# A change to a kernel

A Trainium2 kernel in raw Bass. Each change is traced through the code before it is run; then its result is given, and at the end why.

## The inputs

From the reference program:

~~~python
kernel_name = 'mk_perceiver_d2_seqx_r8_da69f1'
~~~

The reference program's inputs, by name, type and shape:

~~~text
x: float32 [2, 128, 128]
ctx_1024: float32 [2, 2048, 128]
mask_Bx1xSxS2_ff0: float32 [2, 1, 128, 2048]
L0_xattn_wq: float32 [128, 16, 8]
L0_xattn_wk: float32 [128, 16, 8]
L0_xattn_wv: float32 [128, 16, 8]
L0_xattn_wo: float32 [16, 8, 128]
L0_attn_W_dq: float32 [64, 128]
L0_attn_W_uq: float32 [128, 64]
L0_attn_W_dkv: float32 [64, 128]
L0_attn_W_uk: float32 [128, 64]
L0_attn_W_uv: float32 [128, 64]
L0_attn_W_o: float32 [128, 128]
L0_ffn_W: float32 [8, 128, 128]
L0_ffn_b: float32 [8, 128]
L0_ffn_logits: float32 [8]
L0_ffn_u: float32 [8]
L1_xattn_Wq: float32 [128, 128]
L1_xattn_Wk: float32 [128, 128]
L1_xattn_Wv: float32 [128, 128]
L1_xattn_Wo: float32 [128, 128]
L1_xattn_bo: float32 [128]
L1_attn_attn_w: float32 [384, 128]
L1_attn_attn_b: float32 [384]
L1_attn_out_w: float32 [128, 128]
L1_attn_out_b: float32 [128]
L1_ffn_router_weight: float32 [16, 128]
L1_ffn_e_bias: float32 [16]
L1_ffn_gate_w: float32 [16, 64, 128]
L1_ffn_up_w: float32 [16, 64, 128]
L1_ffn_down_w: float32 [16, 128, 64]
L1_ffn_sh_gate_w: float32 [128, 128]
L1_ffn_sh_up_w: float32 [128, 128]
L1_ffn_sh_down_w: float32 [128, 128]
~~~

## The kernel

This version passes the check below. Parts that the changes do not touch are left out, as marked.

~~~python
from contextlib import ExitStack
import numpy as np
import concourse.bass as bass
from concourse import mybir
F32 = mybir.dt.float32
BF16 = mybir.dt.bfloat16
U16 = mybir.dt.uint16
U32 = mybir.dt.uint32
I32 = mybir.dt.int32
ALU = mybir.AluOpType
ACT = mybir.ActivationFunctionType
AX = mybir.AxisListType
P = 128
B = 2
H = 16
HD = P // H
SK = 2048
NP = H // 2
NN = NP * B
KB = SK // P
PARTS = 3
SLOTS = [(0, 0), (0, 1), (0, 2), (1, 0), (1, 1), (2, 0)]
K_TIMES = [sum(kp == part for kp, _ in SLOTS) for part in range(PARTS)]
K_LOADS = 2 * PARTS
K_BASE = [sum(K_TIMES[:part]) * HD for part in range(PARTS)]
HR = len(SLOTS) * HD
HOFF = 64
VW = HD + 1
VP = 32
Q_BANK = (0, 1, 4, 5)
WARM = 36
EARLY_BANK = ((2, 3, 6, 7), (2, 3, 2, 3))
V_BANK = ((2, 3, 6, 7, 4, 5, 7, 4), (7, 6, 7, 6, 4, 5, 7, 4))
V_EARLY = (3, 4)
K_LATE = (1, 4)
U = 4
E = 16
FB = E * 64 // P
FB1 = FB + 1
GROUPS = 4
SCALE = float(HD) ** -0.5
BIG = 3.0e38
BIGHALF = 2.0e38
EPS = 1e-5
ROUTED_SCALE = 2.5
PK_A = dict(x=0, wk0=256, ident=384, wq0=512, wv0=640, wo0=768)
PK_A1_W = 512
PK_A_W = 896
PK_B = dict(wk1=0, wv1=128, wq1=256, wo1=384, w_oT=512, w_uv=640, w_uk=704, aq=768, ak=896, av=1024,
            aoT=1152, router=1280, hsel=1296, qsel=1300, sel_o=1304, bq=1322, bk=1323,
            fill=1324, nfill=1325, upper=1326)
PK_B_W = 1454
PK_C = dict(w_dq=0, w_uqT=128, w_dkv=256)
PK_C_W = 384
PK_R = dict(u=0, logits=8, bo1=16, bv=144, bout=272, ebias=400, ones=416)
PK_R_W = 544
PK_M = dict(gate=0, up=1152, down=2304)
PK_M_W = 3456
K1_BANK = (0, 1, 2, 3)
S_BANK = ((4, 5, 6, 7), (0, 1, 2, 3))
PV_BANK = (4, 0)
BACK_BANK = (5, 1)
SUF_BANK = 6
def perceiver_kernel(nc, packA, packB, packC, packR, packM, ffnW, ffnb, mask, ctxT, selq_d, rep_d, cm_d, out):
    with ExitStack() as ctx:
        def sb(name, shape, dt=F32):
            return ctx.enter_context(nc.sbuf_tensor(name, shape, dt))
        sems = {}
        def S(name):
            if name not in sems:
                sems[name] = ctx.enter_context(nc.semaphore(name))
            return sems[name]
        bank = ctx.enter_context(nc.psum_tensor("bank", [P, 8, 512], F32))
        kscr = nc.dram_tensor("k_scratch", (2, B, PARTS, H, HD, SK), BF16, kind="Internal").ap()
        wA = sb("wA", [P, PK_A_W])
        wB = sb("wB", [P, PK_B_W])
        wC = sb("wC", [64, PK_C_W])
        wR = sb("wR", [1, PK_R_W])
        wM = sb("wM", [P, PK_M_W])
        ctxT_s = sb("ctxT_s", [P, B * SK])
        mask_s = sb("mask_s", [P, B, SK])
        selq = sb("selq", [P, 2 * PARTS * P], BF16)
        rep = sb("rep", [PARTS * E, FB * P], BF16)
        ident_b = sb("ident_b", [P, P], BF16)
        cm = sb("cm", [P, 2, 4, P], BF16)
        kparts = sb("kparts", [P, PARTS, B * SK], BF16)
        k_rest = [sb(f"k_rest{i}", [P, 512]) for i in range(4)]
        v_all = [sb(f"v_all{l}", [P, B, KB, H, VW]) for l in range(2)]
        kpair = [sb(f"kpair{i}", [P, SK], BF16) for i in range(U)]
        q_rows = sb("q_rows", [P, NP, B * P], BF16)
        q_rest = sb("q_rest", [P, B * P])
        q_parts = sb("q_parts", [P, PARTS, B * P], BF16)
        q_exp = [sb(f"q_exp{i}", [P, P], BF16) for i in range(2)]
        mx = [sb(f"mx{i}", [P, 4, 2]) for i in range(2)]
        negm = [sb(f"negm{i}", [P, 2]) for i in range(2)]
        m_rows = [sb(f"m_rows{i}", [P, P], BF16) for i in range(2)]
        probs = sb("probs", [P, 4, 512])
        o_sb = [sb(f"o_sb{i}", [P, P]) for i in range(2)]
        o_rec = sb("o_rec", [P, B, H])
        onorm = sb("onorm", [P, B, P])
        oT = sb("oT", [P, B * P])
        x = wA[:, 0:B * P].rearrange("p (b d) -> p b d", b=B)
        st = sb("st", [P, B, 6])
        mv = sb("mv", [P, B, 2])
        ve = sb("ve", [P, B])
        mhalf = sb("mhalf", [P, B])
        y0 = sb("y0", [P, B])
        yt = sb("yt", [P, B])
        rstd = sb("rstd", [P, B])
        xn = sb("xn", [P, B, P])
        xnT = sb("xnT", [P, B * P])
        dead_v = v_all[0][:, :, :, :, :].rearrange("p b k h w -> p (b k h w)")
        kexp = dead_v[:, 0:B * 4 * P].rearrange("p (b j k) -> p b j k", b=B, j=4)
        qexp = dead_v[:, B * 4 * P + B * H * VP:2 * B * 4 * P + B * H * VP].rearrange("p (b g q) -> p b g q", b=B, g=4)
        v32 = dead_v[:, B * 4 * P:B * 4 * P + B * H * VP].rearrange("p (b h w) -> p b h w", b=B, h=H)
        s_sb = sb("s_sb", [P, 2 * 4, 512])
        wide = mask_s[:, :, :].rearrange("p b (w n) -> p (b w) n", n=512)
        o_flat = wide[:, 4:6, :]
        q_s = sb("q_s", [P, B, P])
        k_s = sb("k_s", [P, B, P])
        bq_s = sb("bq_s", [P, 1])
# ... lines 122 to 148 left out
        r_v8 = sb("r_v8", [P, B, 8])
        r_top = sb("r_top", [P, B, 8])
        r_top4 = sb("r_top4", [P, B, 8])
        r_mr = sb("r_mr", [P, B, 8])
        r_gm = sb("r_gm", [P, B, 8])
        r_msk = sb("r_msk", [P, B, E])
        r_mr2 = sb("r_mr2", [P, B, E])
        r_sum = sb("r_sum", [P, B])
        comb = sb("comb", [P, B, E])
        comb_rest = sb("comb_rest", [P, B, E])
        comb_parts = sb("comb_parts", [P, B, PARTS, E], BF16)
        combT = sb("combT", [PARTS * E, B * P], BF16)
        f_t = s_sb[:, :, :].rearrange("p w n -> p (w n)")[:, 0:FB1 * 256].rearrange("p (f t) -> p f t", t=256)
        f_h = dead_v[:, 0:FB1 * 256].rearrange("p (f t) -> p f t", t=256)
        f_a = kpair[0][:, :].bitcast(F32)[:, 0:512].rearrange("p (i t) -> p i t", i=2)
        f_c = wide[:, 0:4, :].rearrange("p w (i t) -> p (w i) t", t=256)
        def A_(k, w=P):
            return wA[:, PK_A[k]:PK_A[k] + w]
        def B_(k, w=P):
            return wB[:, PK_B[k]:PK_B[k] + w]
        def C_(k):
            return wC[:, PK_C[k]:PK_C[k] + P]
        def R_(k, w=P):
            return wR[0:1, PK_R[k]:PK_R[k] + w]
        ident = A_("ident")
        ones_row = R_("ones")
        sel_o = B_("sel_o", 18)
        WK = [A_("wk0"), B_("wk1")]
        WV = [A_("wv0"), B_("wv1")]
        WQ = [A_("wq0"), B_("wq1")]
        WO = [A_("wo0"), B_("wo1")]
        def heads_ps(b):
            return bank[:, 7 - b, 256:256 + H * 9].rearrange("p (h c) -> p h c", c=9)
        def s_max_of(b):
            v = s_neg[:, b, :].rearrange("p (j r) -> p j r", j=4)[:, :, 0:P]
            return v.rearrange("p j (g r) -> p g j r", r=32)[:, :, :, 0]
        def r_bank(k):
            return 2 if k % 2 else 7
        def k_bank(l, c):
            return K1_BANK[c] if l else 4 + c
        def load_head(eng, l, p, b, u, a):
            for kp in range(PARTS):
                times = K_TIMES[kp]
                row = a * HOFF + K_BASE[kp]
                src = kscr[l, b, kp, p * 2 + a:p * 2 + a + 1, :, :].rearrange("h d t -> (h d) t")
                src = src.unsqueeze(1).to_broadcast([HD, times, SK])
                eng.dma_start(kpair[u][row:row + times * HD, :], src).then_inc(S(f"k_loaded{u}"), 16)
        block = ctx.enter_context(nc.Block())
        @block.sync
        def _(sp):
            sp.dma_start(wA[:, 0:PK_A1_W], packA[:, 0:PK_A1_W]).then_inc(S("in_A"), 16)
            sp.dma_start(ctxT_s[:, 0:1024], ctxT[:, 0:1024]).then_inc(S("in_ctx0"), 16)
            sp.dma_start(wA[:, PK_A1_W:PK_A_W], packA[:, PK_A1_W:PK_A_W]).then_inc(S("in_A2"), 16)
            sp.dma_start(ctxT_s[:, 1024:2048], ctxT[:, 1024:2048]).then_inc(S("in_ctx1"), 16)
            sp.dma_start(selq[:, :].bitcast(U16), selq_d).then_inc(S("in_selq"), 16)
            for c in range(2, 4):
                sp.dma_start(ctxT_s[:, c * 1024:(c + 1) * 1024], ctxT[:, c * 1024:(c + 1) * 1024]) \
                    .then_inc(S(f"in_ctx{c}"), 16)
            for b in range(B):
                sp.dma_start(mask_s[:, b, :], mask[b, 0, :, :]).then_inc(S(f"in_mask{b}"), 16)
            def store_k(l, b, half):
                sp.wait_ge(S("k_low"), 8 * l + 4 * b + 2 * half + 2)
                t = half * SK // 2
                for kp in range(PARTS):
                    sp.dma_start(kscr[l, b, kp, :, :, t:t + SK // 2],
                                 kparts[:, kp, b * SK + t:b * SK + t + SK // 2]).then_inc(S(f"k_stored{b}"), 16)
            def load_k(l, p, b, u):
                for a in range(2):
                    load_head(sp, l, p, b, u, a)
            def cross_k(l, n):
                if n % NP == 0:
                    sp.wait_ge(S(f"k_stored{n // NP}"), 16 * 2 * PARTS * (l + 1))
                if l or n >= U:
                    sp.wait_ge(S("b_done"), 8 * (NN * l + n - U + 1))
                load_k(l, n % NP, n // NP, n % U)
            for half in range(2):
                store_k(0, 0, half)
            sp.wait_ge(S("k_stored0"), 16 * 2 * PARTS)
            sp.wait_ge(S("k_ones"), U)
            load_head(sp, 0, 0, 0, 0, 0)
            for n in range(1, 3):
                cross_k(0, n)
            sp.dma_start(wB[:, :], packB).then_inc(S("in_B"), 16)
            for n in range(3, 6):
                cross_k(0, n)
            for half in range(2):
                store_k(0, 1, half)
                cross_k(0, 6 + half)
            sp.dma_start(biases[:, :, :].rearrange("p k d -> p (k d)"),
                         packR[0:1, PK_R["bo1"]:PK_R["bo1"] + 3 * P].to_broadcast([P, 3 * P])).then_inc(S("in_bias"), 16)
            sp.dma_start(wC[:, :], packC).then_inc(S("in_C"), 16)
            for n in range(8, NN):
                cross_k(0, n)
            sp.dma_start(wM[:, :], packM).then_inc(S("in_M"), 16)
            sp.dma_start(rep[:, :].bitcast(U16), rep_d).then_inc(S("in_M"), 16)
            sp.dma_start(cm[:, :, :, :].rearrange("p t c k -> p (t c k)").bitcast(U16), cm_d).then_inc(S("in_M"), 16)
            sp.wait_ge(S("idx"), 1)
            idx = sp.value_load(gidx[0:1, 0:1], min_val=0, max_val=7)
            sp.dma_start(wsel[:, :], ffnW[bass.ds(idx, 1), :, :]).then_inc(S("in_sel"), 16)
            sp.dma_start(bsel[:, :], ffnb[bass.ds(idx, 1), :].to_broadcast([P, P])).then_inc(S("in_sel"), 16)
            for half in range(2):
                store_k(1, 0, half)
            for n in range(6):
                cross_k(1, n)
            for half in range(2):
                store_k(1, 1, half)
                cross_k(1, 6 + half)
            for n in range(8, NN):
                cross_k(1, n)
            sp.wait_ge(S("y_ready"), 2)
            sp.dma_start(out.rearrange("b t d -> t b d"), x).then_inc(S("out_done"), 16)
            sp.wait_ge(S("out_done"), 16)
        @block.gpsimd
        def _(pool):
            pool.memset(mhalf[:, :], -0.5).then_inc(S("mhalf"), 1)
            two_ones = float(np.array([0x3F80, 0x3F80], np.uint16).view(np.float32)[0])
            for i in range(U):
                pool.memset(kpair[i][:, :].bitcast(F32), two_ones).then_inc(S("k_ones"), 1)
            def norm(ph):
                pool.wait_ge(S(f"{ph}_var"), 1)
                pool.tensor_tensor(y0[:, :], ve[:, :], mhalf[:, :], ALU.pow).then_inc(S(f"{ph}_y0"), 1)
            def prep_k(l, c):
                pool.wait_ge(S("k_mid"), 4 * l + c + 1)
                cols = slice(c * 512, (c + 1) * 512)
                pool.tensor_tensor(kparts[:, 2, cols], k_rest[c][:, :], kparts[:, 1, cols], ALU.subtract) \
                    .then_inc(S("k_low"), 1)
            def split_k(l, i):
                cols = slice((4 + i) * 512, (5 + i) * 512)
                done = 3 * (4 * l + i)
                pool.wait_ge(S("k_staged"), 4 * l + i + 1)
                pool.wait_ge(S("k_low"), 8 * l + 4 + i)
                if l and i == 0:
                    pool.wait_ge(S("k_stored1"), 16 * 2 * PARTS)
                pool.tensor_copy(kparts[:, 0, cols], s_sb[:, i, :]).then_inc(S("k_pool"), 1)
                pool.wait_ge(S("k_pool"), done + 1)
                pool.tensor_tensor(k_rest[i][:, :], s_sb[:, i, :], kparts[:, 0, cols], ALU.subtract) \
                    .then_inc(S("k_pool"), 1)
                pool.wait_ge(S("k_pool"), done + 2)
                pool.tensor_copy(kparts[:, 1, cols], k_rest[i][:, :]).then_inc(S("k_pool"), 1)
                pool.wait_ge(S("k_pool"), done + 3)
                pool.tensor_tensor(kparts[:, 2, cols], k_rest[i][:, :], kparts[:, 1, cols], ALU.subtract) \
                    .then_inc(S("k_low"), 1)
            def cross(l):
                g0 = NN * l
                for i in range(4 - K_LATE[l]):
                    split_k(l, i)
                for n in range(NN):
                    g = g0 + n
                    m3 = m_rows[n % 2][:, :].rearrange("q (a r) -> q a r", a=2)
                    pool.wait_ge(S("neg_done"), g + 1)
                    if g >= 2:
                        pool.wait_ge(S("qe_rows"), g - 1)
                    pool.tensor_copy(m3[:, :, HR], negm[n % 2][:, :]).then_inc(S("m_high"), 1)
                    pool.wait_ge(S("m_high"), g + 1)
                    pool.tensor_tensor(m3[:, :, HR + 1], negm[n % 2][:, :], m3[:, :, HR], ALU.subtract) \
                        .then_inc(S("m_rows"), 1)
                    if n < K_LATE[l]:
                        split_k(l, 4 - K_LATE[l] + n)
            def self_attention(l):
                if l:
                    pool.wait_ge(S("v32"), 2)
                    pool.wait_ge(S("in_bias"), 16)
                    v = v32[:, :, :, 0:HD]
                    bias = biases[:, 1, :].rearrange("p (h d) -> p h d", h=H).unsqueeze(1)
                    pool.tensor_tensor(v, v, bias.to_broadcast([P, B, H, HD]), ALU.add).then_inc(S("v_biased"), 1)
                pool.wait_ge(S("q_s"), l + 1)
                for b in range(B):
                    pool.tensor_tensor(qexp[:, b, :, :], q_s[:, b, :].unsqueeze(1).to_broadcast([P, 4, P]),
                                       B_("hsel", 4).unsqueeze(2).to_broadcast([P, 4, P]), ALU.mult) \
                        .then_inc(S("qexp"), 1)
            pool.wait_ge(S("mhalf"), 1)
# ... lines 320 to 331 left out
            pool.wait_ge(S("v32_zero"), 1)
            pool.memset(v32[:, :, :, HD:HD + 1], 1.0).then_inc(S("v32_ones"), 1)
            norm("n1")
            self_attention(0)
# ... lines 336 to 346 left out
        def _(act):
            act.dma_start(wR[:, :], packR).then_inc(S("in_R"), 16)
            chain = [0]
            def link(ins):
                chain[0] += 1
                ins.then_inc(S("act_link"), 1)
                act.wait_ge(S("act_link"), chain[0])
            def copy(dst, src, scale=1.0):
                return act.activation(dst, src, ACT.Copy, scale=scale)
            def prep_k(l, c):
                act.wait_ge(S("k_proj"), 4 * l + c + 1)
                if l and c == 0:
                    act.wait_ge(S("k_stored0"), 16 * 2 * PARTS)
                copy(kparts[:, 0, c * 512:(c + 1) * 512], bank[:, k_bank(l, c), :]).then_inc(S("k_high"), 1)
            def stage_k(l, i):
                act.wait_ge(S("k_ramp"), 4 * l + i + 1)
                copy(s_sb[:, i, :], bank[:, EARLY_BANK[l][i], :]).then_inc(S("k_staged"), 1)
            def prep_v(l, c):
                act.wait_ge(S("v_proj"), 8 * l + c + 1)
                copy(v_all[l][:, c // 4, c % 4 * 4:c % 4 * 4 + 4, :, 0:HD],
                     bank[:, V_BANK[l][c], :].rearrange("p (k h d) -> p k h d", k=4, h=H)).then_inc(S("v_copied"), 1)
            def norm(ph):
                act.wait_ge(S(f"{ph}_xnTp"), 1)
                copy(xnT[:, :], bank[:, 0, 0:256]).then_inc(S(f"{ph}_xnT"), 1)
            def query(l):
                act.wait_ge(S("q_proj"), l + 1)
                copy(q_parts[:, 0, :], bank[:, 1, 0:256], SCALE).then_inc(S("q_high"), 1)
            def put_rows(l, k):
                act.wait_ge(S("q_placed"), l + 1)
                copy(q_rows[:, 2 * k:2 * k + 2, :], bank[:, Q_BANK[k], :].rearrange("p (i q) -> p i q", i=2)) \
                    .then_inc(S("q_rows"), 1)
            def cross(l):
                g0 = NN * l
                def put_qe(n):
                    act.wait_ge(S("qe_rows"), g0 + n + 1)
                    copy(q_exp[n % 2][:, :], bank[:, 6, 0:P]).then_inc(S("qe_put"), 1)
                def take_o(n):
                    act.wait_ge(S("pv_done"), 4 * (g0 + n + 1))
                    copy(o_sb[n % 2][:, :], bank[:, 7, 0:P]).then_inc(S("o_taken"), 1)
                def exp_unit(n, j):
                    act.wait_ge(S("b_done"), 8 * (g0 + n) + j + 1)
                    if j % 2 == 0 and 4 * (g0 + n) + j // 2 >= 2:
                        act.wait_ge(S("pv_done"), 4 * (g0 + n) + j // 2 - 1)
                    act.activation(probs[:, j % 4, :], bank[:, 4 + j % 2, :], ACT.Exp).then_inc(S("exp_done"), 1)
                k1_after = {(14, 7): 0, (15, 2): 1, (15, 4): 2, (15, 6): 3}
                if l:
                    for k in range(2):
                        put_rows(l, k)
                else:
                    act.wait_ge(S("gum_sum"), 1)
                    act.activation(gum[:, 33:34], gum[:, 32:33], ACT.Ln).then_inc(S("gum_lse"), 1)
                    act.wait_ge(S("gum_lse"), 1)
                    act.activation(gum[:, 62:63], gum[:, 33:34], ACT.Exp, scale=-1.0)
                for c in range(V_EARLY[l], 8):
                    prep_v(l, c)
                put_qe(0)
                for n in range(NN):
                    for j in range(8):
                        exp_unit(n, j)
                        if j == 1 and n:
                            take_o(n - 1)
                        if j == 5 and n + 1 < NN:
                            put_qe(n + 1)
                        if l == 0 and (n, j) in k1_after:
                            prep_k(1, k1_after[n, j])
                take_o(NN - 1)
                act.wait_ge(S("oT_p"), l + 1)
                copy(oT[:, :], bank[:, 0, 0:256]).then_inc(S("oT"), 1)
            def self_attention(l):
# ... lines 416 to 423 left out
                    copy(k_s[:, :, :], wide_k).then_inc(S("k_s"), 1)
                    copy(q_s[:, :, :], wide_q, SCALE).then_inc(S("q_s"), 1)
                act.wait_ge(S("v_self"), l + 1)
                act.wait_ge(S("v32_ones"), 1)
                copy(v32[:, :, :, 0:HD], bank[:, 3, 0:256].rearrange("p (b h d) -> p b h d", b=B, d=HD)) \
                    .then_inc(S("v32"), 1)
                def exp_fill(b):
                    act.wait_ge(S("s_neg"), 2 * l + b + 1)
                    act.activation(e_fill[:, b, :].rearrange("p (g j) -> p g j", g=4),
                                   s_max_of(b), ACT.Exp,
                                   bias=B_("fill", 1)).then_inc(S("e_fill"), 1)
                def exp_group(b, g):
                    act.wait_ge(S("st_done"), 8 * l + 4 * b + g + 1)
                    act.activation(s_sb[:, 4 * b + g, :], bank[:, S_BANK[b][g], :], ACT.Exp).then_inc(S("s_exp"), 1)
                def flat(b):
                    act.wait_ge(S("pv_self"), 8 * l + 4 * b + 4)
                    copy(o_flat[:, b, :], bank[:, PV_BANK[b], :]).then_inc(S("o_flat"), 1)
                act.wait_ge(S("neg_t"), 2 * l + 1)
                copy(s_row[:, 0, :, :].rearrange("p j q -> p (j q)"), bank[:, S_BANK[0][3], :]).then_inc(S("s_row"), 1)
                if l:
                    exp_fill(0)
                for g in range(4):
                    exp_group(0, g)
                if l:
                    exp_fill(1)
                for g in range(4):
                    exp_group(1, g)
                for b in range(B):
                    flat(b)
                if l:
                    act.wait_ge(S("attT_p"), 1)
                    copy(attT[:, :], bank[:, 3, 0:256]).then_inc(S("attT"), 1)
            act.wait_ge(S("in_R"), 16)
            link(act.activation(gum[:, 0:8], R_("u", 8), ACT.Ln))
            act.activation(gum[:, 8:16], gum[:, 0:8], ACT.Ln, scale=-1.0).then_inc(S("gum_ln"), 1)
            act.wait_ge(S("gum_shift"), 1)
            act.activation(gum[:, 24:32], gum[:, 16:24], ACT.Exp).then_inc(S("gum_exp"), 1)
            for c in range(3):
                prep_k(0, c)
            norm("n0")
            prep_k(0, 3)
            query(0)
            for i in range(4):
                stage_k(0, i)
            act.wait_ge(S("in_mask1"), 16)
            act.activation(probs[:, :, :].rearrange("p w n -> p (w n)"), mask_s[:, 1, :], ACT.Abs,
                           accum_out=flag_f[:, 1:2]).then_inc(S("mask1_sum"), 1)
            for k in range(2):
                put_rows(0, k)
            for c in range(V_EARLY[0]):
                prep_v(0, c)
            act.wait_ge(S("k_stored0"), 16 * 2 * PARTS)
            act.wait_ge(S("k_ones"), U)
            load_head(act, 0, 0, 0, 0, 1)
            cross(0)
            for c in range(2):
                prep_v(1, c)
            norm("n1")
            self_attention(0)
            for c in range(2, 4):
                prep_v(1, c)
            for i in range(2):
                stage_k(1, i)
            norm("n2")
            for i in range(2, 4):
                stage_k(1, i)
            norm("n3")
            query(1)
            cross(1)
            norm("n4")
            self_attention(1)
            norm("n5")
            act.wait_ge(S("r_logits"), 1)
            act.activation(r_e[:, :, :], bank[:, 1, 0:2 * E].rearrange("p (b e) -> p b e", b=B),
                           ACT.Exp, scale=-1.0).then_inc(S("r_exp"), 1)
            def tanh(f):
                act.wait_ge(S("f_done"), f + 1)
                act.activation(f_t[:, f, :], bank[:, 3 + f % 4, 0:256], ACT.Tanh, scale=0.5) \
                    .then_inc(S("f_tanh"), 1)
            for f in range(4):
                tanh(f)
            act.wait_ge(S("combT_p"), 1)
            copy(combT[:, :], bank[0:PARTS * E, 2, 0:256]).then_inc(S("combT"), 1)
            for f in range(4, FB1):
                tanh(f)
                if f - 4 < FB // 2:
                    act.wait_ge(S("rep_done"), f - 3)
                    copy(f_c[:, 2 * f - 8:2 * f - 6, :], bank[:, r_bank(f - 4), :].rearrange("p (i t) -> p i t", i=2)) \
                        .then_inc(S("f_weight"), 1)
        @block.vector
        def _(dve):
            chain = [0]
            def link(ins):
                chain[0] += 1
                ins.then_inc(S("dve_link"), 1)
                dve.wait_ge(S("dve_link"), chain[0])
            V = nc.vector
            for i in range(2):
                V.memset(m_rows[i][:, :], 0.0).then_inc(S("m_zero"), 1)
                V.memset(v_all[i][:, :, :, :, HD:VW], 1.0).then_inc(S("v_zero"), 1)
            V.memset(ones_sq[:, :], 1.0)
            V.memset(r_gs[:, :, :], -BIG)
# ... lines 526 to 528 left out
            def fold(step):
                dve.wait_ge(S(f"fold{step}"), 1)
                if step == 1:
                    V.tensor_copy(w_g[:, :], bank[:, 4, 0:P])
                    V.tensor_copy(w_gT[:, :], bank[:, 4, P:2 * P])
                    V.tensor_copy(v_eff[:, :], bank[0:64, 4, 2 * P:3 * P]).then_inc(S("fold1_c"), 1)
                elif step == 2:
                    V.tensor_copy(wv_eff[:, :], bank[:, 5, 0:P])
                    V.tensor_copy(k_effT[:, :], bank[0:64, 5, P:2 * P]).then_inc(S("fold2_c"), 1)
                else:
                    V.tensor_copy(wk_eff[:, :], bank[:, 4, 0:P]).then_inc(S("fold3_c"), 1)
# ... lines 540 to 558 left out
            def prep_k(l, c):
                k = 4 * l + c
                cols = slice(c * 512, (c + 1) * 512)
                dve.wait_ge(S("k_high"), k + 1)
                V.tensor_tensor(k_rest[c][:, :], bank[:, k_bank(l, c), :], kparts[:, 0, cols], ALU.subtract) \
                    .then_inc(S("k_rest1"), 1)
                dve.wait_ge(S("k_rest1"), k + 1)
                V.tensor_copy(kparts[:, 1, cols], k_rest[c][:, :]).then_inc(S("k_mid"), 1)
            def query(l):
                dve.wait_ge(S("q_high"), l + 1)
                link(V.scalar_tensor_tensor(q_rest[:, :], bank[:, 1, 0:256], SCALE, q_parts[:, 0, :],
                                            ALU.mult, ALU.subtract))
                link(V.tensor_copy(q_parts[:, 1, :], q_rest[:, :]))
                V.tensor_tensor(q_parts[:, 2, :], q_rest[:, :], q_parts[:, 1, :], ALU.subtract) \
                    .then_inc(S("q_split"), 1)
            def choose():
                dve.wait_ge(S("gum_lse"), 1)
                link(V.tensor_scalar(gum[:, 36:44], gum[:, 16:24], gum[:, 33:34], None, ALU.subtract))
                dve.wait_ge(S("gum_ln"), 1)
                link(V.tensor_tensor(gum[:, 44:52], gum[:, 36:44], gum[:, 8:16], ALU.subtract))
                link(V.max(gum[:, 52:60], gum[:, 44:52]))
                V.max_index(gidx[:, :], gum[:, 52:60], gum[:, 44:52]).then_inc(S("idx"), 1)
            def put_rows(l, k):
                dve.wait_ge(S("q_placed"), l + 1)
                V.tensor_copy(q_rows[:, 2 * k:2 * k + 2, :],
                              bank[:, Q_BANK[k], :].rearrange("p (i q) -> p i q", i=2)).then_inc(S("q_rows2"), 1)
            def cross(l):
                g0 = NN * l
                def maxima(n, w):
                    dve.wait_ge(S("a_done"), 4 * (g0 + n) + w + 1)
                    V.tensor_reduce(mx[n % 2][:, w, :], bank[:, 2 * (w % 2):2 * (w % 2) + 2, :], AX.X, ALU.max) \
                        .then_inc(S("max_done"), 1)
                def negate(n):
                    dve.wait_ge(S("max_done"), 4 * (g0 + n + 1))
                    if g0 + n >= 2:
                        dve.wait_ge(S("m_rows"), g0 + n - 1)
                    V.tensor_reduce(negm[n % 2][:, :], mx[n % 2][:, :, :].rearrange("p w a -> p a w"), AX.X, ALU.max,
                                    negate=True).then_inc(S("neg_done"), 1)
                def divide():
                    dve.wait_ge(S("o_heads"), g0 + NN)
                    for b in range(B):
                        V.reciprocal(o_rec[:, b, :], heads_ps(b)[:, :, HD]).then_inc(S("o_rec"), 1)
                    for b in range(B):
                        dve.wait_ge(S("o_rec"), B * l + b + 1)
                        V.tensor_tensor(onorm[:, b, :].rearrange("p (h d) -> p h d", h=H), heads_ps(b)[:, :, 0:HD],
                                        o_rec[:, b, :].unsqueeze(2).to_broadcast([P, H, HD]), ALU.mult) \
                            .then_inc(S("o_div"), 1)
                if l:
                    for k in range(2, 4):
                        put_rows(l, k)
                for w in range(4):
                    maxima(0, w)
                negate(0)
                for w in range(2):
                    maxima(1, w)
                for n in range(NN):
                    if n + 1 < NN:
                        maxima(n + 1, 2)
                        maxima(n + 1, 3)
                    elif l == 0:
                        prep_k(1, 1)
                        prep_k(1, 2)
                    if n + 1 < NN:
                        negate(n + 1)
                    if l == 0 and n == 2:
                        choose()
                    if n + 2 < NN:
                        maxima(n + 2, 0)
                        maxima(n + 2, 1)
                    elif l == 0:
                        prep_k(1, 0 if n + 1 < NN else 3)
                divide()
                if l == 0:
                    fold(1)
                for b in range(B):
                    dve.wait_ge(S("o_out"), 2 * l + b + 1)
                    last = V.tensor_tensor(x[:, b, :], bank[:, 1 + b, 0:P], x[:, b, :], ALU.add)
                link(last)
            def self_attention(l, within=None):
                heads4 = B_("hsel", 4).unsqueeze(2).to_broadcast([P, 4, P])
                def expand_k(b):
                    dve.wait_ge(S("k_s"), l + 1)
                    V.tensor_tensor(kexp[:, b, :, :], k_s[:, b, :].unsqueeze(1).to_broadcast([P, 4, P]), heads4,
                                    ALU.mult).then_inc(S("kexp"), 1)
                def s_max(b):
                    dve.wait_ge(S("sa_done"), 2 * l + b + 1)
                    neg = s_max_of(b)
                    if l == 0 and b == 0:
                        dve.wait_ge(S("neg_zero"), 1)
                    for i in range(2):
# ... lines 649 to 655 left out
                def finish(b):
                    if l:
                        dve.wait_ge(S("suf"), 1)
                        dve.wait_ge(S("e_fill"), b + 1)
                        w = H * VW
                        suf = bank[:, SUF_BANK, b * w:(b + 1) * w].rearrange("p (h c) -> p h c", c=VW)
                        link(V.tensor_tensor(o_fill[:, b, :, :], suf,
                                             e_fill[:, b, :].unsqueeze(2).to_broadcast([P, H, VW]), ALU.mult))
                    dve.wait_ge(S("o_back"), 2 * l + b + 1)
                    o = bank[:, BACK_BANK[b], :].rearrange("p (h w) -> p h w", w=VP)
                    if l:
                        link(V.tensor_tensor(o_fill[:, b, :, :], o_fill[:, b, :, :], o[:, :, 0:VW], ALU.add))
                        o = o_fill[:, b, :, :]
                    link(V.reciprocal(s_rec[:, b, :], o[:, :, HD]))
                    V.tensor_tensor(att[:, b, :].rearrange("p (h d) -> p h d", h=H), o[:, :, 0:HD],
                                    s_rec[:, b, :].unsqueeze(2).to_broadcast([P, H, HD]), ALU.mult) \
                        .then_inc(S("att"), 1)
                for b in range(B):
                    expand_k(b)
                for b in range(B):
                    s_max(b)
                dve.wait_ge(S("neg_t"), 2 * l + 2)
                V.tensor_copy(s_row[:, 1, :, :].rearrange("p j q -> p (j q)"), bank[:, S_BANK[1][3], :]).then_inc(S("s_row"), 1)
                if within:
                    within()
                for b in range(B):
                    finish(b)
                dve.wait_ge(S("att"), 2 * l + 2)
                if l == 0:
                    link(V.tensor_tensor(x[:, :, :], att[:, :, :], x[:, :, :], ALU.add))
                else:
                    dve.wait_ge(S("att_out"), 1)
                    link(V.tensor_tensor(x[:, :, :], bank[:, 4, 0:256].rearrange("p (b d) -> p b d", b=B), x[:, :, :],
                                         ALU.add))
            dve.wait_ge(S("in_R"), 16)
            link(V.tensor_reduce(gum[:, 34:35], R_("logits", 8), AX.X, ALU.max))
            V.tensor_scalar(gum[:, 16:24], R_("logits", 8), gum[:, 34:35], None, ALU.subtract) \
                .then_inc(S("gum_shift"), 1)
            def gum_sum():
                dve.wait_ge(S("gum_exp"), 1)
                V.tensor_reduce(gum[:, 32:33], gum[:, 24:32], AX.X, ALU.add).then_inc(S("gum_sum"), 1)
            dve.wait_ge(S("in_A"), 16)
            norm("n0", gum_sum)
            for c in range(4):
                prep_k(0, c)
            query(0)
            dve.wait_ge(S("in_mask0"), 16)
            V.tensor_scalar(s_sb[:, 4:8, :].rearrange("p w n -> p (w n)"), mask_s[:, 0, :], 0.0, None, ALU.not_equal,
                            ALU.add, accum_out=flag_f[:, 0:1])
            for k in range(2, 4):
                put_rows(0, k)
            dve.wait_ge(S("mask1_sum"), 1)
            V.tensor_scalar(flag_f[:, 2:3], flag_f[:, 1:2], 0.0, None, ALU.not_equal).then_inc(S("flag_rows"), 1)
            dve.wait_ge(S("flag_sum"), 1)
            V.tensor_copy(flag_i[:, :], bank[0:1, 7, 0:1]).then_inc(S("flag"), 1)
            cross(0)
            def add_bias(bias, ready):
                ready()
                link(V.tensor_tensor(x[:, :, :], x[:, :, :], bias.unsqueeze(1).to_broadcast([P, B, P]), ALU.add))
            def n1_before():
                fold(2)
            def n1_after():
                fold(3)
            norm("n1", n1_before, n1_after)
            self_attention(0)
            norm("n2")
            dve.wait_ge(S("n2_xn"), B)
            add_bias(bsel[:, :], lambda: dve.wait_ge(S("in_sel"), 32))
            dve.wait_ge(S("ff_out"), 1)
            link(V.tensor_tensor(x[:, :, :], bank[:, 1, 0:256].rearrange("p (b d) -> p b d", b=B), x[:, :, :], ALU.add))
            norm("n3")
            query(1)
            add_bias(biases[:, 0, :], lambda: dve.wait_ge(S("in_bias"), 16))
            cross(1)
            V.tensor_scalar(bq_s[:, :], B_("bq", 1), SCALE, None, ALU.mult).then_inc(S("bq_s"), 1)
            norm("n4")
            self_attention(1, lambda: add_bias(biases[:, 2, :], lambda: None))
            norm("n5")
            dve.wait_ge(S("r_exp"), 1)
            link(V.tensor_scalar(r_e[:, :, :], r_e[:, :, :], 1.0, None, ALU.add))
            link(V.reciprocal(r_sc[:, :, :], r_e[:, :, :]))
            link(V.tensor_tensor(r_scb[:, :, :], r_sc[:, :, :],
                                 bank[:, 1, 64:64 + E].unsqueeze(1).to_broadcast([P, B, E]), ALU.add))
            g4 = r_scb[:, :, :].rearrange("p b (g k) -> p (b g) k", k=4)
            V.tensor_tensor(r_six[:, :, 0:3], g4[:, :, 0:3], g4[:, :, 1:4], ALU.add)
            V.tensor_tensor(r_six[:, :, 3:5], g4[:, :, 0:2], g4[:, :, 2:4], ALU.add)
            link(V.tensor_tensor(r_six[:, :, 5:6], g4[:, :, 0:1], g4[:, :, 3:4], ALU.add))
            link(V.tensor_reduce(r_gs[:, :, 0:4], r_six[:, :, :].rearrange("p (b g) s -> p b g s", b=B), AX.X, ALU.max))
            for b in range(B):
                last = V.max(r_v8[:, b, :], r_gs[:, b, :])
            link(last)
            link(V.tensor_copy(r_top[:, :, 0:2], r_v8[:, :, 0:2]))
            for b in range(B):
                last = V.match_replace(r_mr[:, b, :], r_top[:, b, :], r_gs[:, b, :], BIG)
            link(last)
            link(V.tensor_scalar(r_gm[:, :, :], r_mr[:, :, :], BIGHALF, None, ALU.is_ge))
            link(V.tensor_tensor(r_msk[:, :, :].rearrange("p b (g k) -> p b g k", k=4),
                                 r_scb[:, :, :].rearrange("p b (g k) -> p b g k", k=4),
                                 r_gm[:, :, 0:4].unsqueeze(3).to_broadcast([P, B, GROUPS, 4]), ALU.mult))
            link(V.tensor_scalar(r_msk[:, :, :], r_msk[:, :, :], 0.0, None, ALU.add))
            for b in range(B):
                last = V.max(r_v8[:, b, :], r_msk[:, b, :])
            link(last)
# ... lines 759 to 767 left out
            link(V.tensor_scalar(r_sum[:, :], r_sum[:, :], ROUTED_SCALE, None, ALU.mult))
            link(V.tensor_tensor(comb[:, :, :], r_mr2[:, :, :], r_sum[:, :].unsqueeze(2).to_broadcast([P, B, E]),
                                 ALU.mult))
            link(V.tensor_copy(comb_parts[:, :, 0, :], comb[:, :, :]))
# ... lines 772 to 791 left out
        def _(pe):
            T = nc.tensor
            def mm(out_, lhsT, rhs, start=True, stop=True, **kw):
                return T.matmul(out_, lhsT=lhsT, rhs=rhs, start=start, stop=stop, **kw)
            def prep_k(l, c):
                if l == 0:
                    pe.wait_ge(S(f"in_ctx{c // 2}"), 16)
                mm(bank[:, k_bank(l, c), :], WK[l], ctxT_s[:, c * 512:(c + 1) * 512]).then_inc(S("k_proj"), 1)
            def early_k(l, i):
                if l == 0:
                    pe.wait_ge(S(f"in_ctx{2 + i // 2}"), 16)
                    if i >= 2:
                        pe.wait_ge(S("k_rest1"), i + 1)
                elif i >= 2:
                    pe.wait_ge(S("k_staged"), 4 + i - 1)
                mm(bank[:, EARLY_BANK[l][i], :], WK[l], ctxT_s[:, (4 + i) * 512:(5 + i) * 512]).then_inc(S("k_ramp"), 1)
            def v_tile(out_, l, t):
                return mm(out_, ctxT_s[:, t * P:(t + 1) * P], WV[l])
            def prep_v(l, c):
                used = [i for i in range(c) if V_BANK[l][i] == V_BANK[l][c]]
                if used:
                    pe.wait_ge(S("v_copied"), 8 * l + used[-1] + 1)
                for i in range(4):
                    last = v_tile(bank[:, V_BANK[l][c], i * P:(i + 1) * P], l, 4 * c + i)
                last.then_inc(S("v_proj"), 1)
            def transpose_xn(ph):
                for b in range(B):
                    pe.wait_ge(S(f"{ph}_xn"), b + 1)
                    last = T.transpose(bank[:, 0, b * P:(b + 1) * P], xn[:, b, :], ident)
                last.then_inc(S(f"{ph}_xnTp"), 1)
            def norm(ph):
                transpose_xn(ph)
                pe.wait_ge(S(f"{ph}_xnT"), 1)
            def query(l):
                mm(bank[:, 1, 0:256], WQ[l], xnT[:, :]).then_inc(S("q_proj"), 1)
            def place_q():
                for i in range(2):
                    for s in range(PARTS):
                        for g in range(4):
                            r = slice(32 * g, 32 * g + 32)
                            o = (i * PARTS + s) * P
                            last = mm(bank[:, Q_BANK[g], i * 256:(i + 1) * 256], selq[r, o:o + P],
                                      q_parts[r, s, :], start=(s == 0), stop=(s == PARTS - 1))
                last.then_inc(S("q_placed"), 1)
            def cross(l, masked):
                g0 = NN * l
                def put_exp(n):
                    pe.wait_ge(S("m_rows"), g0 + n + 1)
                    if g0 + n:
                        pe.wait_ge(S("qe_put"), g0 + n)
                    mm(bank[:, 6, 0:P], m_rows[n % 2][:, :], ident_b[:, :], stop=False)
                    mm(bank[:, 6, 0:P], ident_b[:, :], q_rows[:, n % NP, (n // NP) * P:(n // NP + 1) * P], start=False) \
                        .then_inc(S("qe_rows"), 1)
                def a_ready(n, w):
                    if w == 0:
                        pe.wait_ge(S(f"k_loaded{n % U}"), K_LOADS * 16 * ((g0 + n) // U + 1))
                    if 4 * (g0 + n) + w >= 2:
                        pe.wait_ge(S("max_done"), 4 * (g0 + n) + w - 1)
                def a_head(n, w, a):
                    rows, keys = slice(a * HOFF, (a + 1) * HOFF), slice(w * 512, (w + 1) * 512)
                    o = bank[:, 2 * (w % 2) + a, :]
                    last = mm(o, q_rows[rows, n % NP, (n // NP) * P:(n // NP + 1) * P], kpair[n % U][rows, keys],
                              stop=not masked)
                    if masked:
                        last = mm(o, ident, mask_s[:, n // NP, keys], start=False)
                    return last
                def b_unit(n, j):
                    k, a = j // 2, j % 2
                    rows = slice(a * HOFF, (a + 1) * HOFF)
                    if j == 0:
                        pe.wait_ge(S("qe_put"), g0 + n + 1)
                    if n == 0 and j < 2:
                        pe.wait_ge(S("v_copied"), 8 * (l + 1))
                    if 8 * (g0 + n) + j >= 2:
                        pe.wait_ge(S("exp_done"), 8 * (g0 + n) + j - 1)
                    for t in range(4):
                        c = 4 * k + t
                        o = bank[:, 4 + j % 2, t * P:(t + 1) * P]
                        last = mm(o, kpair[n % U][rows, c * P:(c + 1) * P], q_exp[n % 2][rows, :], stop=not masked)
                        if masked:
                            last = mm(o, mask_s[:, n // NP, c * P:(c + 1) * P], ident, start=False)
                    last.then_inc(S("b_done"), 1)
                def pv_group(n, k):
                    if k == 0 and g0 + n:
                        pe.wait_ge(S("o_taken"), g0 + n)
                    pe.wait_ge(S("exp_done"), 8 * (g0 + n) + 2 * k + 2)
                    for t in range(4):
                        for a in range(2):
                            row = (2 * a + t % 2) * 32
                            last = mm(bank[row:row + VW, 7, 0:P], v_all[l][:, n // NP, 4 * k + t, n % NP * 2 + a, :],
                                      probs[:, 2 * (k % 2) + a, t * P:(t + 1) * P],
                                      start=(k == 0 and t < 2), stop=(k == KB // 4 - 1 and t >= 2))
                    last.then_inc(S("pv_done"), 1)
                def heads(n):
                    if g0 + n == 0:
                        pe.wait_ge(S("in_B"), 16)
                    pe.wait_ge(S("o_taken"), g0 + n + 1)
                    mm(heads_ps(n // NP)[:, n % NP * 2:n % NP * 2 + 2, :], o_sb[n % 2][:, :], sel_o) \
                        .then_inc(S("o_heads"), 1)
                k1_at = {(14, 3): 0, (15, 0): 1, (15, 1): 2, (15, 2): 3}
# ... lines 892 to 902 left out
                for n in range(NN):
                    for k in range(4):
                        an, aw = (n + 1, 2 + k) if k < 2 else (n + 2, k - 2)
                        if k == 3 and n + 1 < NN:
                            put_exp(n + 1)
                        b_unit(n, 2 * k)
# ... lines 909 to 912 left out
                        b_unit(n, 2 * k + 1)
                        if k == 1 and n:
                            heads(n - 1)
                        if l == 0 and (n, k) in k1_at:
                            if n + 1 < NN:
                                pe.wait_ge(S("max_done"), 4 * NN)
# ... lines 919 to 947 left out
            def self_attention(l):
# ... lines 949 to 961 left out
                def group(g):
                    return slice(32 * g, 32 * g + 32)
                def mask(b, t, groups):
                    for c in range(4):
                        for g in groups:
                            mm(bank[group(c), S_BANK[b][g], :].rearrange("p (j k) -> p j k", j=4),
                               ident_b[group(g), group(g)], cm[group(g), t, c, :].unsqueeze(1).to_broadcast([32, 4, P]),
                               stop=False)
                def scores(b):
                    if b:
                        pe.wait_ge(S("q_s"), l + 1)
                        pe.wait_ge(S("v32"), l + 1)
                    mask(b, 0, range(4))
                    pe.wait_ge(S("q_s"), l + 1)
                    pe.wait_ge(S("kexp"), 2 * l + b + 1)
                    for g in range(4):
                        last = mm(bank[:, S_BANK[b][g], :], q_s[group(g), b, :],
                                  kexp[group(g), b, :, :].rearrange("p j k -> p (j k)"), start=False)
                    last.then_inc(S("sa_done"), 1)
                def neg_rows(b):
                    pe.wait_ge(S("s_neg"), 2 * l + b + 1)
                    for j in range(4):
                        last = T.transpose(bank[:, S_BANK[b][3], j * P:(j + 1) * P],
                                           s_neg[:, b, j * P:(j + 1) * P], ident)
                    last.then_inc(S("neg_t"), 1)
                def turned(b):
                    pe.wait_ge(S("k_s"), l + 1)
                    pe.wait_ge(S("qexp"), 2 * l + b + 1)
                    mask(b, 1, range(3))
                    for g in range(4):
                        if g == 3:
                            pe.wait_ge(S("s_row"), 2 * l + b + 1)
                            mask(b, 1, range(3, 4))
                        mm(bank[:, S_BANK[b][g], :], k_s[group(g), b, :],
                           qexp[group(g), b, :, :].rearrange("p j q -> p (j q)"), start=False, stop=False)
                def subtract(b):
                    for g in range(4):
                        mm(bank[:, S_BANK[b][g], :], ones_sq[group(g), :],
                           s_row[group(g), b, :, :].rearrange("p j q -> p (j q)"), start=False)                             .then_inc(S("st_done"), 1)
                def values(b, g):
                    if g == 0 and b == 0:
                        pe.wait_ge(S("v_biased"), 1) if l else pe.wait_ge(S("v32"), 1)
                    pe.wait_ge(S("s_exp"), 8 * l + 4 * b + g + 1)
                    for t in range(4):
                        last = mm(bank[t * 32:(t + 1) * 32, PV_BANK[b], g * P:(g + 1) * P], v32[:, b, 4 * g + t, :],
                                  s_sb[:, 4 * b + g, t * P:(t + 1) * P])
                    last.then_inc(S("pv_self"), 1)
                def back(b):
                    pe.wait_ge(S("o_flat"), 2 * l + b + 1)
                    for g in range(4):
                        last = T.transpose(bank[:, BACK_BANK[b], g * P:(g + 1) * P], o_flat[:, b, g * P:(g + 1) * P], ident)
                    last.then_inc(S("o_back"), 1)
# ... lines 1014 to 1067 left out
            pe.wait_ge(S("idents"), 1)
            entries = pe.value_load(flag_i[0:1, 0:1], min_val=0, max_val=P * B * SK)
            with pe.If(entries > 0):
                cross(0, True)
# ... lines 1072 to 1107 left out
            def inner(f):
                if f >= 4:
                    pe.wait_ge(S("f_inner"), f - 3)
                o = bank[:, 3 + f % 4, :]
                for k, c in (("gate", 0), ("up", 256)):
                    w = wM[:, PK_M[k] + f * P:PK_M[k] + (f + 1) * P]
                    last = mm(o[:, c:c + 256], w, xnT[:, :])
                last.then_inc(S("f_done"), 1)
            def weights(k):
                if k >= 2:
                    pe.wait_ge(S("f_weight"), k - 1)
                for i in range(2):
                    last = mm(bank[:, r_bank(k), i * 256:(i + 1) * 256],
                              rep[:, (2 * k + i) * P:(2 * k + i + 1) * P], combT[:, :])
                last.then_inc(S("rep_done"), 1)
            def down(f, first, final):
                pe.wait_ge(S("f_scaled"), f + 1) if f < FB else pe.wait_ge(S("f_inner"), FB1)
                for b in range(B):
                    last = mm(bank[:, b, 0:P], f_h[:, f, b * P:(b + 1) * P],
                              wM[:, PK_M["down"] + f * P:PK_M["down"] + (f + 1) * P], start=first, stop=final)
                return last
# ... lines 1129 to 1131 left out
            for b in range(B):
                last = mm(bank[0:PARTS * E, 2, b * P:(b + 1) * P], comb_parts[:, b, :, :].rearrange("p s e -> p (s e)"),
                          ident_b[:, :])
            last.then_inc(S("combT_p"), 1)
# ... lines 1136 to 1146 left out
def constants():
    one = np.uint16(0x3F80)
    selq = np.zeros((P, 2, PARTS, P), np.uint16)
    for h in range(H):
        for kp, qp in SLOTS:
            for d in range(HD):
                selq[h * HD + d, h // 2 % 2, qp, (h % 2) * HOFF + K_BASE[kp] + d * K_TIMES[kp] + qp] = one
    sel_o = np.zeros((P, 2, 9), np.float32)
    for t in range(4):
# ... lines 1156 to 1159 left out
    for h in range(H):
        hsel[h * HD:(h + 1) * HD, h % 4] = 1.0
        qsel[h * HD:(h + 1) * HD, h // 4] = SCALE
    rep = np.zeros((PARTS, E, FB * P), np.uint16)
    for e in range(E):
        rep[:, e, e * 64:(e + 1) * 64] = one
    rep = rep.reshape(PARTS * E, FB * P)
    fill = np.full((P, 1), -10000.0, np.float32)
    fill[P - 1] = -BIG
# ... lines 1169 to 1171 left out
    cm = np.tile(cm.reshape(32, 8 * P), (4, 1)).astype(np.uint16)
    return cm, fill, later.T.astype(np.float32), selq.reshape(P, 2 * PARTS * P), sel_o.reshape(P, 18), hsel, qsel, rep
def kernel(**inp):
    import concourse.bacc as bacc
# ... lines 1176 to 1180 left out
    packA = np.concatenate([x[0], x[1], f["L0_xattn_wk"].reshape(P, P), ident, f["L0_xattn_wq"].reshape(P, P),
                            f["L0_xattn_wv"].reshape(P, P), f["L0_xattn_wo"].reshape(P, P)], axis=1)
    aw = f["L1_attn_attn_w"].reshape(H, 3, HD, P)
    ab = f["L1_attn_attn_b"].reshape(H, 3, HD)
    aq, ak, av = (aw[:, i].reshape(P, P).T for i in range(3))
    bq, bk, bv = (ab[:, i].reshape(P) for i in range(3))
# ... lines 1187 to 1194 left out
    packM = np.concatenate([f["L1_ffn_gate_w"].reshape(E * 64, P).T, f["L1_ffn_sh_gate_w"].T,
                            f["L1_ffn_up_w"].reshape(E * 64, P).T, f["L1_ffn_sh_up_w"].T,
                            down.reshape(FB1, P, P).transpose(1, 0, 2).reshape(P, FB1 * P)], axis=1)
    ctxT = f["ctx_1024"].reshape(B * SK, P).T
    ins = dict(packA=packA, packB=packB, packC=packC, packR=packR, packM=packM, ffnW=f["L0_ffn_W"], ffnb=f["L0_ffn_b"],
               mask=f["mask_Bx1xSxS2_ff0"], ctxT=ctxT, selq_d=selq, rep_d=rep, cm_d=cm)
    nc = bacc.Bacc("TRN2", target_bir_lowering=False, num_devices=1)
    arrays, args = {}, []
    for name, a in ins.items():
        a = np.ascontiguousarray(a)
        arrays["in_" + name] = a
        args.append(nc.dram_tensor("in_" + name, a.shape, mybir.dt.from_np(a.dtype), kind="ExternalInput").ap())
    out = nc.dram_tensor("out_0", (B, P, P), F32, kind="ExternalOutput").ap()
# ... lines 1208 to 1211 left out
~~~

## The check

Each version is built for the chip and then run in the instruction-level simulator with its race detector on. The run must end, and the outputs must be finite and agree with the reference within bounds. A version can fail by a data race, a semaphore race, a deadlock, NaN or inf, wrong values, a read of memory that it has not written, or a refusal by the build. The simulator fills memory that was never written with NaN and refuses most reads of bytes that still belong to an earlier tile.

## Change 1, to the kernel above

~~~diff
--- before.py
+++ after.py
@@ -71,6 +71,7 @@
                 sems[name] = ctx.enter_context(nc.semaphore(name))
             return sems[name]
         bank = ctx.enter_context(nc.psum_tensor("bank", [P, 8, 512], F32))
+        kfirst = nc.dram_tensor("k_first_rows", (2 * HD, PARTS, SK), BF16, kind="Internal").ap()
         kscr = nc.dram_tensor("k_scratch", (2, B, PARTS, H, HD, SK), BF16, kind="Internal").ap()
         wA = sb("wA", [P, PK_A_W])
         wB = sb("wB", [P, PK_B_W])
@@ -193,6 +194,12 @@
                 src = kscr[l, b, kp, p * 2 + a:p * 2 + a + 1, :, :].rearrange("h d t -> (h d) t")
                 src = src.unsqueeze(1).to_broadcast([HD, times, SK])
                 eng.dma_start(kpair[u][row:row + times * HD, :], src).then_inc(S(f"k_loaded{u}"), 16)
+        def first_head(eng, a):
+            for kp in range(PARTS):
+                times = K_TIMES[kp]
+                row = a * HOFF + K_BASE[kp]
+                src = kfirst[a * HD:(a + 1) * HD, kp, :].unsqueeze(1).to_broadcast([HD, times, SK])
+                eng.dma_start(kpair[0][row:row + times * HD, :], src).then_inc(S("k_loaded0"), 16)
         block = ctx.enter_context(nc.Block())
         @block.sync
         def _(sp):
@@ -221,11 +228,13 @@
                 if l or n >= U:
                     sp.wait_ge(S("b_done"), 8 * (NN * l + n - U + 1))
                 load_k(l, n % NP, n // NP, n % U)
-            for half in range(2):
-                store_k(0, 0, half)
-            sp.wait_ge(S("k_stored0"), 16 * 2 * PARTS)
+            store_k(0, 0, 0)
+            sp.wait_ge(S("k_low"), 4)
+            sp.dma_start(kfirst, kparts[0:2 * HD, :, 0:SK]).then_inc(S("k_first"), 16)
+            store_k(0, 0, 1)
+            sp.wait_ge(S("k_first"), 16)
             sp.wait_ge(S("k_ones"), U)
-            load_head(sp, 0, 0, 0, 0, 0)
+            first_head(sp, 0)
             for n in range(1, 3):
                 cross_k(0, n)
             sp.dma_start(wB[:, :], packB).then_inc(S("in_B"), 16)
@@ -468,13 +477,13 @@
             act.wait_ge(S("in_mask1"), 16)
             act.activation(probs[:, :, :].rearrange("p w n -> p (w n)"), mask_s[:, 1, :], ACT.Abs,
                            accum_out=flag_f[:, 1:2]).then_inc(S("mask1_sum"), 1)
+            act.wait_ge(S("k_ones"), U)
+            act.wait_ge(S("k_first"), 16)
+            first_head(act, 1)
             for k in range(2):
                 put_rows(0, k)
             for c in range(V_EARLY[0]):
                 prep_v(0, c)
-            act.wait_ge(S("k_stored0"), 16 * 2 * PARTS)
-            act.wait_ge(S("k_ones"), U)
-            load_head(act, 0, 0, 0, 0, 1)
             cross(0)
             for c in range(2):
                 prep_v(1, c)
@@ -702,12 +711,12 @@
             dve.wait_ge(S("in_mask0"), 16)
             V.tensor_scalar(s_sb[:, 4:8, :].rearrange("p w n -> p (w n)"), mask_s[:, 0, :], 0.0, None, ALU.not_equal,
                             ALU.add, accum_out=flag_f[:, 0:1])
-            for k in range(2, 4):
-                put_rows(0, k)
             dve.wait_ge(S("mask1_sum"), 1)
             V.tensor_scalar(flag_f[:, 2:3], flag_f[:, 1:2], 0.0, None, ALU.not_equal).then_inc(S("flag_rows"), 1)
             dve.wait_ge(S("flag_sum"), 1)
             V.tensor_copy(flag_i[:, :], bank[0:1, 7, 0:1]).then_inc(S("flag"), 1)
+            for k in range(2, 4):
+                put_rows(0, k)
             cross(0)
             def add_bias(bias, ready):
                 ready()
~~~

### Trace

1. The hunks, in diff order.
 - A new DRAM tensor `kfirst`, shape (16, 3, 2048), BF16.
 - A new helper `first_head(eng, a)`: three DMAs from `kfirst` into `kpair[0]`, counted on `k_loaded0`.
 - SP: the loop over `store_k(0, 0, half)` is unrolled, with a wait `k_low >= 4` and a DMA `kparts[0:16, :, 0:2048]` to `kfirst` (`k_first` +16) between the halves. The wait `k_stored0 >= 96` is replaced by `k_first >= 16`, and `load_head(sp, ...)` by `first_head(sp, 0)`.
 - ACT: the waits `k_ones` and `k_first` plus `first_head(act, 1)` now stand before `put_rows`. The old `k_stored0` wait and `load_head` after `prep_v` are gone.
 - DVE: `put_rows` for k = 2, 3 moves below the flag instructions.

2. Shape and contents of `kfirst`. HD = 128/16 = 8, so partitions 0..15 hold heads 0 and 1, which are the pair p = 0. `kparts[0:2 * HD, :, 0:SK]` is [16, 3, 2048], equal to the destination. For a = 1, `kfirst[8:16, kp, :]` is [8, 2048], expanded to [8, times, 2048]. The old source, `kscr[0, 0, kp, 1:2]` flattened, was the same [8, 2048]. K_TIMES counts SLOTS per part: 3, 2, 1. K_BASE is 0, 24, 40. The rows for a = 1 are 64..87, 88..103 and 104..111, as before. Rows and order agree.

3. Is the whole `kfirst` source written when its DMA is issued? `store_k(0, 0, 0)` waits for `k_low >= 2`, and the new line waits for `k_low >= 4`. GpSimd `prep_k(0, c)` adds one per c after `k_mid >= c + 1`, and `k_mid` follows `k_rest1`, which follows `k_high >= c + 1`. `split_k(0, 0)` itself waits for `k_low >= 4`, so it cannot supply one of the first four. At 4, columns 0..2047 of all three parts are in place. This read is ordered.

4. Readers of `kfirst`. SP waits `k_first >= 16` before `first_head(sp, 0)`; ACT does the same before `first_head(act, 1)`. One DMA increments `k_first`, and 16 is its full count, which the Trainium skill's DMA page gives as the value that means all data landed. `k_ones >= 4` orders both against the GpSimd memsets of `kpair`. `k_loaded0` receives 3 x 16 from each queue, 96 in all, equal to `K_LOADS * 16` for n = 0. No smaller wait on that count is printed.

5. Does a later write to `kparts` overtake the `kfirst` read? The next write to columns 0..2047 is ACT `prep_k(1, 0)`, inside `cross(0)`. ACT has waited for `k_first >= 16` by then, and the DVE and GpSimd writes follow through `k_high` and `k_mid`. That hazard is closed.

6. Which waits left with the removed SP line? Formerly `k_stored0 >= 96` stood ahead of every SP load from `kscr[0, 0]`. After the change the SP sequence is: store half 0 (three DMAs), the `kfirst` DMA, store half 1 (three DMAs), wait `k_first`, wait `k_ones`, `first_head`, then `cross_k(0, 1)`.

7. Does `cross_k(0, 1)` restore the wait? Its first line is `if n % NP == 0:` with NP = 8. For n = 1, 1 % 8 = 1, so there is no `k_stored0` wait. The second test, `if l or n >= U`, is false for l = 0, n = 1, U = 4. So `load_k(0, 1, 0, 1)` is issued at once and reads `kscr[0, 0, kp, 2:3, :, :]` and `kscr[0, 0, kp, 3:4, :, :]`, all 2048 columns. Those bytes are written by the six store DMAs: `kscr[l, b, kp, :, :, t:t + SK // 2]` covers every head, 1024 columns per half.

8. Could something else order those stores before that load? `k_first >= 16` belongs to the `kfirst` DMA, issued before half 1 was issued at all, so it cannot speak for half 1. `k_ones` comes from memsets. `first_head` only issues DMAs and SP does not wait for them. The shared queue does not help: the Trainium skill's DMA page says two DMAs through the same engine and queue are not ordered for a read after a write, only the completion semaphore is. The sync block is printed whole in this stretch, so no hidden line can add a wait on SP. The load for n = 1 and the stores of `kscr[0, 0]` are unordered.

9. Other trips. n = 2 gets no wait either. n = 3 follows `in_B`, which is only incremented there. For n = 4..7 the wait is `b_done >= 8 * (n - 3)`, which leads back to PE work on earlier units, with no printed `k_stored0` wait on the path. At n = 8, `cross_k` waits `k_stored1 >= 96`, which covers batch 1. A middle trip, n = 5, reads `kscr[0, 0]` heads 10 and 11, again never tied to `k_stored0`. At l = 1, n = 0, the wait is `k_stored0 >= 192`, which is sound.

10. ACT order. `first_head(act, 1)` blocks ACT on `k_first`, which needs `k_low >= 4`; the ACT feeders `prep_k(0, 0..3)` come earlier in ACT's program, and the DVE ones precede its flag code. No cycle appears in the printed lines. ACT's remaining `k_stored0` wait in `prep_k(1, 0)` protects `kparts`, not SP's early reads.

11. DVE move. `put_rows` reads banks 4 and 5 and adds `q_rows2`; the flag copy reads bank 7. Where PE waits for `q_rows2` and issues `flag_sum` is among the omitted PE lines, so whether they form a cycle cannot be settled. `flag_rows` itself depends on ACT's `mask1_sum`, which now comes before ACT's `k_first` wait, so it is not held by the new code.

12. Weighing. The new path for head pair 0 is complete: source, count, rows and reuse all hold. The fault is in what the removed SP wait also guarded: from n = 1 on, SP reads `kscr[0, 0]` in DRAM with no semaphore tying it to the stores. That absence holds on every schedule, so the forecast is that the race detector reports a DRAM write/read pair; stale NaN would only be a later consequence. The remaining doubt is whether the detector treats one queue's DMAs as ordered.

Verdict before the run: it fails with a data race (chance of passing: 8 in 100).

### Result

The version failed with a data race.

~~~text
RaceCondition: Single-core race (core 0)
READ(k_scratch) without proper synchronization with prior op WRITE(k_scratch) that updates k_stored0 to 64, but this READ only waited on k_stored0 >= 48. Both are SDMA packets (numbered per (queue, engine) ring, over the whole run, in the order their producers registered them): prior is packets on HWDGE queue of SP (qSPDynamicHW) engines 0,1,2,3,4,5,6,7,8,9,10,11,12,13,14,15 (#13 on engine 0); current is packets on HWDGE queue of SP (qSPDynamicHW) engines 0,1,2,3,4,5,6,7 (#19 on engine 0): the two DMAs spray these bytes over their engines differently (or the simulator does not know which engin [cut]
Prior Instruction I-68 :  SP DMACopy wait:S[k_low]>=4 out=[dt.bfloat16@k_scratch_set+1024:[[2048, 128], [1, 1024]]] in=[dt.bfloat16@kparts_set+1024:[[12288, 128], [1, 1024]]] queue=qSPDynamicHW mode=Copy oob_is_err=True cce_op=AluOpType.bypass single_packet=False ant_dge_precooked=True  update:S[k_stored0]+=16
Current Instruction I-76 :  SP DMACopy out=[dt.bfloat16@kpair1_set:[[2048, 24], [1, 1], [1, 2048]]] in=[dt.bfloat16@k_scratch_set+32768:[[2048, 8], [0, 3], [1, 2048]]] queue=qSPDynamicHW mode=Copy oob_is_err=True cce_op=AluOpType.bypass single_packet=False ant_dge_precooked=False  update:S[k_loaded1]+=16
~~~

## Trying a fix

Steps 7 and 8 found it: I-68 is half 1's kp 0 store, raising k_stored0 to 64; I-76 is cross_k(0, 1) filling kpair1. Waiting for 96 after first_head(sp, 0) covers all six stores and loads n = 1 to 7, leaving head 0 early.

~~~diff
--- before.py
+++ after.py
@@ -236,4 +236,5 @@
             sp.wait_ge(S("k_ones"), U)
             first_head(sp, 0)
+            sp.wait_ge(S("k_stored0"), 16 * 2 * PARTS)
             for n in range(1, 3):
                 cross_k(0, n)
~~~

All six stores precede the wait in SP's program, so 96 is reachable without a new cycle, and the next increments of k_stored0 come only in layer 1. Every later load from kscr[0, 0] follows the wait. The remaining risk is the moved DVE put_rows: omitted PE lines may need q_rows2 before flag_sum, or reuse a bank, and the first fault may have hidden that. Chance of passing: 87 in 100.

The patched version passed the check.

The run confirms that a full wait behind `first_head(sp, 0)` orders the later layer 0 loads and that the moved `put_rows` deadlocks nothing here; the patched version was not run on a chip. It cures the fault. The loads for n = 1 and 2, and `in_B` behind them, again wait for all six stores, while both first heads keep their early path. The forecast's doubt about `flag_sum` rested on left-out PE lines.

## Why change 1 failed

Before the change, SP's wait for the full count of `k_stored0` protected the first head and, by standing ahead of them in SP's program, the layer 0 loads that have no such wait of their own. The deciding rule is in the Trainium skill's DMA page: a DMA that reads what an earlier DMA wrote needs that DMA's full semaphore count, and the same queue does not replace it. A chip could therefore read bytes of `kscr[0, 0]` before the half-1 stores have landed.

The trace in hindsight. The forecast was right. Steps 6 to 8 decided it: the removed wait, the guard false at n = 1, and the queue giving no order. The end of step 8, the n = 5 remark in step 9 and "no semaphore tying it to the stores" in step 12 claim too much: the message counts the read of n = 1 as having waited for `k_stored0 >= 48`, so for the detector the half-0 stores are ordered before it and the half-1 stores are not. The wait on `k_first` fits that: the `kfirst` copy is issued after the half-0 stores and before the half-1 stores, and on each engine its semaphore increment lands only after that engine's earlier writes. The doubt in step 12, whether one queue's DMAs count as ordered, is settled for this pair: both are on qSPDynamicHW, sprayed over 16 and 8 engines, and the pair is reported. Step 11 rested on left-out PE lines; the patched version keeps that DVE move, and its run shows no deadlock there.

To carry over. When a change replaces a full-count semaphore wait by one for a smaller copy, check every later access that had no wait of its own and was ordered only by the removed one, starting with the later instructions of the same engine's program.
